# First raw-Bass version of the whole DLRM tower: embedding gather into DRAM scratch, two CIN layers as matmuls over folded and replicated products, and the three-layer top MLP

A Trainium2 kernel in raw Bass, reviewed for correctness before it was run.

## The reference

~~~python
import numpy as np
import jax
import jax.numpy as jnp
def _softmax(x, axis=-1):
    return jax.nn.softmax(x, axis=axis)
def _gelu(x):
    return jax.nn.gelu(x, approximate=True)
def _silu(x):
    return jax.nn.silu(x)
def _sigmoid(x):
    return jax.nn.sigmoid(x)
def _layernorm(x, axis=-1, eps=1e-05):
    m = jnp.mean(x, axis=axis, keepdims=True)
    v = jnp.var(x, axis=axis, keepdims=True)
    return (x - m) / jnp.sqrt(v + eps)
def _scatter_add(tgt, idx, src, axis=0):
    return tgt.at[idx].add(src)
def _segment_sum(src, seg, n):
    return jax.ops.segment_sum(src, seg, n)
kernel_name = 'mk_dlrm_tower_d1_rec_r8_eec207'
def setup_inputs(seed: int=0):
    np.random.seed(seed)
    _w = jnp.asarray
    def _rec_inputs():
        import jax
        import jax.numpy as jnp
        _tk = jax.random.key(seed)
        dense_ctx = jax.random.normal(jax.random.fold_in(_tk, 190), (1024, 16), jnp.float32)
        ids = jnp.stack([jax.random.randint(jax.random.fold_in(_tk, 200 + f), (1024,), 0, v, jnp.int32) for f, v in enumerate([1250, 12500, 12500, 125000, 125000, 12500, 125000, 1250, 1000, 12500, 1000, 12500, 1250, 1000, 12500, 1250, 1000, 12500, 1000, 1250, 1250, 1000, 1000, 12500, 1000, 1250, 1250, 1250, 1000, 1000, 1000, 1000])], axis=1)
        tbl_0 = 0.05 * jax.random.normal(jax.random.fold_in(_tk, 500 + 0), (1250, 64), jnp.float32)
        tbl_1 = 0.05 * jax.random.normal(jax.random.fold_in(_tk, 500 + 1), (12500, 64), jnp.float32)
        tbl_2 = 0.05 * jax.random.normal(jax.random.fold_in(_tk, 500 + 2), (12500, 64), jnp.float32)
        tbl_3 = 0.05 * jax.random.normal(jax.random.fold_in(_tk, 500 + 3), (125000, 64), jnp.float32)
        tbl_4 = 0.05 * jax.random.normal(jax.random.fold_in(_tk, 500 + 4), (125000, 64), jnp.float32)
        tbl_5 = 0.05 * jax.random.normal(jax.random.fold_in(_tk, 500 + 5), (12500, 64), jnp.float32)
        tbl_6 = 0.05 * jax.random.normal(jax.random.fold_in(_tk, 500 + 6), (125000, 64), jnp.float32)
        tbl_7 = 0.05 * jax.random.normal(jax.random.fold_in(_tk, 500 + 7), (1250, 64), jnp.float32)
        tbl_8 = 0.05 * jax.random.normal(jax.random.fold_in(_tk, 500 + 8), (1000, 64), jnp.float32)
        tbl_9 = 0.05 * jax.random.normal(jax.random.fold_in(_tk, 500 + 9), (12500, 64), jnp.float32)
        tbl_10 = 0.05 * jax.random.normal(jax.random.fold_in(_tk, 500 + 10), (1000, 64), jnp.float32)
        tbl_11 = 0.05 * jax.random.normal(jax.random.fold_in(_tk, 500 + 11), (12500, 64), jnp.float32)
        tbl_12 = 0.05 * jax.random.normal(jax.random.fold_in(_tk, 500 + 12), (1250, 64), jnp.float32)
        tbl_13 = 0.05 * jax.random.normal(jax.random.fold_in(_tk, 500 + 13), (1000, 64), jnp.float32)
        tbl_14 = 0.05 * jax.random.normal(jax.random.fold_in(_tk, 500 + 14), (12500, 64), jnp.float32)
        tbl_15 = 0.05 * jax.random.normal(jax.random.fold_in(_tk, 500 + 15), (1250, 64), jnp.float32)
        tbl_16 = 0.05 * jax.random.normal(jax.random.fold_in(_tk, 500 + 16), (1000, 64), jnp.float32)
        tbl_17 = 0.05 * jax.random.normal(jax.random.fold_in(_tk, 500 + 17), (12500, 64), jnp.float32)
        tbl_18 = 0.05 * jax.random.normal(jax.random.fold_in(_tk, 500 + 18), (1000, 64), jnp.float32)
        tbl_19 = 0.05 * jax.random.normal(jax.random.fold_in(_tk, 500 + 19), (1250, 64), jnp.float32)
        tbl_20 = 0.05 * jax.random.normal(jax.random.fold_in(_tk, 500 + 20), (1250, 64), jnp.float32)
        tbl_21 = 0.05 * jax.random.normal(jax.random.fold_in(_tk, 500 + 21), (1000, 64), jnp.float32)
        tbl_22 = 0.05 * jax.random.normal(jax.random.fold_in(_tk, 500 + 22), (1000, 64), jnp.float32)
        tbl_23 = 0.05 * jax.random.normal(jax.random.fold_in(_tk, 500 + 23), (12500, 64), jnp.float32)
        tbl_24 = 0.05 * jax.random.normal(jax.random.fold_in(_tk, 500 + 24), (1000, 64), jnp.float32)
        tbl_25 = 0.05 * jax.random.normal(jax.random.fold_in(_tk, 500 + 25), (1250, 64), jnp.float32)
        tbl_26 = 0.05 * jax.random.normal(jax.random.fold_in(_tk, 500 + 26), (1250, 64), jnp.float32)
        tbl_27 = 0.05 * jax.random.normal(jax.random.fold_in(_tk, 500 + 27), (1250, 64), jnp.float32)
        tbl_28 = 0.05 * jax.random.normal(jax.random.fold_in(_tk, 500 + 28), (1000, 64), jnp.float32)
        tbl_29 = 0.05 * jax.random.normal(jax.random.fold_in(_tk, 500 + 29), (1000, 64), jnp.float32)
        tbl_30 = 0.05 * jax.random.normal(jax.random.fold_in(_tk, 500 + 30), (1000, 64), jnp.float32)
        tbl_31 = 0.05 * jax.random.normal(jax.random.fold_in(_tk, 500 + 31), (1000, 64), jnp.float32)
        _rk = jax.random.fold_in(_tk, 7)
        W_top1 = 0.0693375 * jax.random.normal(jax.random.fold_in(_tk, 801), (208, 512), jnp.float32)
        W_top2 = 0.0441942 * jax.random.normal(jax.random.fold_in(_tk, 802), (512, 256), jnp.float32)
        W_top3 = 0.0625 * jax.random.normal(jax.random.fold_in(_tk, 803), (256, 1), jnp.float32)
        b_top1 = jnp.zeros((512,), jnp.float32)
        b_top2 = jnp.zeros((256,), jnp.float32)
        return (dense_ctx, ids, tbl_0, tbl_1, tbl_2, tbl_3, tbl_4, tbl_5, tbl_6, tbl_7, tbl_8, tbl_9, tbl_10, tbl_11, tbl_12, tbl_13, tbl_14, tbl_15, tbl_16, tbl_17, tbl_18, tbl_19, tbl_20, tbl_21, tbl_22, tbl_23, tbl_24, tbl_25, tbl_26, tbl_27, tbl_28, tbl_29, tbl_30, tbl_31, W_top1, b_top1, W_top2, b_top2, W_top3)
    dense_ctx, ids, tbl_0, tbl_1, tbl_2, tbl_3, tbl_4, tbl_5, tbl_6, tbl_7, tbl_8, tbl_9, tbl_10, tbl_11, tbl_12, tbl_13, tbl_14, tbl_15, tbl_16, tbl_17, tbl_18, tbl_19, tbl_20, tbl_21, tbl_22, tbl_23, tbl_24, tbl_25, tbl_26, tbl_27, tbl_28, tbl_29, tbl_30, tbl_31, W_top1, b_top1, W_top2, b_top2, W_top3 = _rec_inputs()
    def _L0_rec_setup():
        import jax, jax.numpy as jnp
        import numpy as np
        F0 = 32
        D = 64
        B = 256
        def _cin_layer(h, h0, W, b):
            Hn = h.shape[1]
            Mn = h0.shape[1]
            Wr = W.reshape(W.shape[0], Hn, Mn)
            x = jnp.einsum('bhd,bmd,ohm->bod', h, h0, Wr) + b[None, :, None]
            return jax.nn.relu(x)
        key = jax.random.key(seed)
        k1, k2, k3 = jax.random.split(key, 3)
        inputs = jax.random.normal(k1, (B, F0, D), dtype=jnp.float32)
        W1 = jax.random.normal(k2, (128, F0 * F0), dtype=jnp.float32) * (1.0 / np.sqrt(F0 * F0))
        b1 = jnp.zeros((128,), dtype=jnp.float32)
        W2 = jax.random.normal(k3, (128, 64 * F0), dtype=jnp.float32) * (1.0 / np.sqrt(64 * F0))
        b2 = jnp.zeros((128,), dtype=jnp.float32)
        return {'inputs': inputs, 'W1': W1, 'b1': b1, 'W2': W2, 'b2': b2}
    _L0_rec_all = _L0_rec_setup()
    _L0_rec_in = {k: v for k, v in _L0_rec_all.items() if k in ('W1', 'b1', 'W2', 'b2')}
    del _L0_rec_all
    return {'dense_ctx': dense_ctx, 'ids': ids, 'tbl_0': tbl_0, 'tbl_1': tbl_1, 'tbl_2': tbl_2, 'tbl_3': tbl_3, 'tbl_4': tbl_4, 'tbl_5': tbl_5, 'tbl_6': tbl_6, 'tbl_7': tbl_7, 'tbl_8': tbl_8, 'tbl_9': tbl_9, 'tbl_10': tbl_10, 'tbl_11': tbl_11, 'tbl_12': tbl_12, 'tbl_13': tbl_13, 'tbl_14': tbl_14, 'tbl_15': tbl_15, 'tbl_16': tbl_16, 'tbl_17': tbl_17, 'tbl_18': tbl_18, 'tbl_19': tbl_19, 'tbl_20': tbl_20, 'tbl_21': tbl_21, 'tbl_22': tbl_22, 'tbl_23': tbl_23, 'tbl_24': tbl_24, 'tbl_25': tbl_25, 'tbl_26': tbl_26, 'tbl_27': tbl_27, 'tbl_28': tbl_28, 'tbl_29': tbl_29, 'tbl_30': tbl_30, 'tbl_31': tbl_31, 'W_top1': W_top1, 'b_top1': b_top1, 'W_top2': W_top2, 'b_top2': b_top2, 'W_top3': W_top3, 'L0_rec_W1': _L0_rec_in['W1'], 'L0_rec_b1': _L0_rec_in['b1'], 'L0_rec_W2': _L0_rec_in['W2'], 'L0_rec_b2': _L0_rec_in['b2']}
def reference(dense_ctx, ids, tbl_0, tbl_1, tbl_2, tbl_3, tbl_4, tbl_5, tbl_6, tbl_7, tbl_8, tbl_9, tbl_10, tbl_11, tbl_12, tbl_13, tbl_14, tbl_15, tbl_16, tbl_17, tbl_18, tbl_19, tbl_20, tbl_21, tbl_22, tbl_23, tbl_24, tbl_25, tbl_26, tbl_27, tbl_28, tbl_29, tbl_30, tbl_31, W_top1, b_top1, W_top2, b_top2, W_top3, L0_rec_W1, L0_rec_b1, L0_rec_W2, L0_rec_b2):
    import jax
    import jax.numpy as jnp
    def _L0_rec_ref(inputs, W1, b1, W2, b2):
        import jax, jax.numpy as jnp
        import numpy as np
        F0 = 32
        D = 64
        B = 256
        def _cin_layer(h, h0, W, b):
            Hn = h.shape[1]
            Mn = h0.shape[1]
            Wr = W.reshape(W.shape[0], Hn, Mn)
            x = jnp.einsum('bhd,bmd,ohm->bod', h, h0, Wr) + b[None, :, None]
            return jax.nn.relu(x)
        h0 = inputs
        x1 = _cin_layer(h0, h0, W1, b1)
        next_hidden = x1[:, :64]
        direct1 = x1[:, 64:]
        direct2 = _cin_layer(next_hidden, h0, W2, b2)
        result = jnp.concatenate([direct1, direct2], axis=1)
        return jnp.sum(result, axis=-1)
    e = jnp.stack([tbl_0[ids[:, 0]], tbl_1[ids[:, 1]], tbl_2[ids[:, 2]], tbl_3[ids[:, 3]], tbl_4[ids[:, 4]], tbl_5[ids[:, 5]], tbl_6[ids[:, 6]], tbl_7[ids[:, 7]], tbl_8[ids[:, 8]], tbl_9[ids[:, 9]], tbl_10[ids[:, 10]], tbl_11[ids[:, 11]], tbl_12[ids[:, 12]], tbl_13[ids[:, 13]], tbl_14[ids[:, 14]], tbl_15[ids[:, 15]], tbl_16[ids[:, 16]], tbl_17[ids[:, 17]], tbl_18[ids[:, 18]], tbl_19[ids[:, 19]], tbl_20[ids[:, 20]], tbl_21[ids[:, 21]], tbl_22[ids[:, 22]], tbl_23[ids[:, 23]], tbl_24[ids[:, 24]], tbl_25[ids[:, 25]], tbl_26[ids[:, 26]], tbl_27[ids[:, 27]], tbl_28[ids[:, 28]], tbl_29[ids[:, 29]], tbl_30[ids[:, 30]], tbl_31[ids[:, 31]]], axis=1)
    z = _L0_rec_ref(e, L0_rec_W1, L0_rec_b1, L0_rec_W2, L0_rec_b2)
    z = z.reshape(z.shape[0], -1)
    h = jnp.concatenate([z, dense_ctx], axis=1)
    h = jnp.maximum(h @ W_top1 + b_top1, 0.0)
    h = jnp.maximum(h @ W_top2 + b_top2, 0.0)
    y = h @ W_top3
    return y
_drawn_inputs = setup_inputs
def setup_inputs(seed=0):
    import zlib
    import numpy as np
    out = dict(_drawn_inputs(seed))
    spreads = {'b_top1': (0.0, 2.0),
     'b_top2': (0.0, 2.0),
     'L0_rec_b1': (0.0, 0.326),
     'L0_rec_b2': (0.0, 0.719)}
    factors = {'tbl_0': 8.0,
     'tbl_1': 8.0,
     'tbl_2': 8.0,
     'tbl_3': 8.0,
     'tbl_4': 8.0,
     'tbl_5': 8.0,
     'tbl_6': 8.0,
     'tbl_7': 8.0,
     'tbl_8': 8.0,
     'tbl_9': 8.0,
     'tbl_10': 8.0,
     'tbl_11': 8.0,
     'tbl_12': 8.0,
     'tbl_13': 8.0,
     'tbl_14': 8.0,
     'tbl_15': 8.0,
     'tbl_16': 8.0,
     'tbl_17': 8.0,
     'tbl_18': 8.0,
     'tbl_19': 8.0,
     'tbl_20': 8.0,
     'tbl_21': 8.0,
     'tbl_22': 8.0,
     'tbl_23': 8.0,
     'tbl_24': 8.0,
     'tbl_25': 8.0,
     'tbl_26': 8.0,
     'tbl_27': 8.0,
     'tbl_28': 8.0,
     'tbl_29': 8.0,
     'tbl_30': 8.0,
     'tbl_31': 8.0,
     'L0_rec_W1': 8.0,
     'L0_rec_W2': 8.0,
     'dense_ctx': 8.0}
    for name, (base, spread) in spreads.items():
        noise = np.random.default_rng([zlib.crc32(name.encode()), seed]).standard_normal(out[name].shape)
        drawn = base * np.exp(spread * noise) if base else spread * noise
        out[name] = jnp.asarray(drawn.astype(out[name].dtype))
    for name, factor in factors.items():
        out[name] = (out[name] * factor).astype(out[name].dtype)
    return out
~~~

## The kernel

A first version; none has passed the check yet.

The kernel gathers the 32 embedding tables on GpSimd into a DRAM scratch laid out by field, with the first 16 fields repeated so that cyclic shifts become plain row offsets. CIN layer 1 uses the symmetry of the outer product: weights are folded to 528 columns, and VectorE multiplies the fields by their shifted copies. CIN layer 2 replicates the first 64 layer-1 outputs and the fields across partitions, so both layers become fp32 matmuls over chunks of 8 batch rows. A two-slot software pipeline joins SP, VectorE, TensorE and ScalarE, ScalarE sums each row with `accum_out`, and the top MLP runs at the end over two halves of the batch.

~~~python
import concourse.bass as bass
from concourse import mybir
from contextlib import ExitStack
B = 1024
F = 32
D = 64
O = 128
H = 64
DENSE = 16
HID1, HID2 = 512, 256
P = 128
CB = 8
N = CB * D
CHUNKS = B // CB
BT = B // P
PAIRS = CHUNKS // 2
PAIRS_PER_BT = P // CB // 2
WRAP = F + F // 2
ROW = B * D
SH = P // F
K1 = (F // 2) // SH
HALF = F // 2
GH, GM = 16, 8
NI, NJ = H // GH, F // GM
def build_dlrm(nc, a):
    fp32 = mybir.dt.float32
    i32 = mybir.dt.int32
    ALU = mybir.AluOpType
    ACT = mybir.ActivationFunctionType
    ctx = ExitStack()
    with ctx:
        def sb(name, shape, dt=fp32):
            return ctx.enter_context(nc.sbuf_tensor(name, shape, dt))
        def ps(name, shape):
            return ctx.enter_context(nc.psum_tensor(name, shape, fp32))
        def sem(name):
            return ctx.enter_context(nc.semaphore(name))
        emb = nc.dram_tensor("emb_rows", [WRAP, ROW], fp32, kind="Internal")
        idx = sb("idx", [P, F], i32)
        gathered = sb("gathered", [P, F, D])
        w1n = sb("w1n", [P, F * F])
        w2n = sb("w2n", [P, H * F])
        w1fold = sb("w1fold", [P, (K1 * SH) * F + HALF])
        w1T = sb("w1T", [P, K1 + 1, O])
        w2T = sb("w2T", [P, NI * NJ, O])
        bias1 = sb("bias1", [P, 1])
        bias2 = sb("bias2", [P, 1])
        ident = sb("ident", [P, P])
        h0 = [sb(f"h0_{s}", [P, N]) for s in range(2)]
        h0shift = [sb(f"h0shift_{s}", [P, K1, N]) for s in range(2)]
        h0half = [sb(f"h0half_{s}", [HALF, N]) for s in range(2)]
        prod1 = [sb(f"prod1_{s}", [P, K1, N]) for s in range(2)]
        prod1h = [sb(f"prod1h_{s}", [HALF, N]) for s in range(2)]
        x1 = [sb(f"x1_{s}", [P, N]) for s in range(2)]
        x1rep = [sb(f"x1rep_{s}", [P, NI, N]) for s in range(2)]
        h0rep = [sb(f"h0rep_{s}", [P, NJ, N]) for s in range(2)]
        prod2 = [sb(f"prod2_{s}", [P, NJ, N]) for s in range(2)]
        relu2 = sb("relu2", [P, N])
        z1 = sb("z1", [P, B])
        z2 = sb("z2", [P, B])
        dense_n = sb("dense_n", [P, BT, DENSE])
        denseT = sb("denseT", [DENSE, B])
        wt1a = sb("wt1a", [P, HID1])
        wt1b = sb("wt1b", [P, HID1])
        wt1c = sb("wt1c", [DENSE, HID1])
        wt2 = sb("wt2", [P, HID1 // P, HID2])
        wt3 = sb("wt3", [P, HID2 // P])
        bt1 = sb("bt1", [P, HID1 // P])
        bt2 = sb("bt2", [P, HID2 // P])
        hid1 = sb("hid1", [P, HID1 // P, N])
        hid2 = sb("hid2", [P, HID2 // P, N])
        y = sb("y", [1, B])
        acc1 = [ps(f"acc1_{s}", [P, N]) for s in range(2)]
        acc2 = [ps(f"acc2_{s}", [P, N]) for s in range(2)]
        tp = [ps(f"tp_{s}", [P, N]) for s in range(2)]
        weights_in = sem("weights_in")
        idx_in = sem("idx_in")
        rows_gathered = sem("rows_gathered")
        emb_stored = sem("emb_stored")
        ident_zero = sem("ident_zero")
        ident_ready = sem("ident_ready")
        weights_grouped = sem("weights_grouped")
        tp_filled = sem("tp_filled")
        tp_copied = sem("tp_copied")
        h0_in = [sem(f"h0_in_{s}") for s in range(2)]
        h0rep_in = [sem(f"h0rep_in_{s}") for s in range(2)]
        x1rep_in = [sem(f"x1rep_in_{s}") for s in range(2)]
        prod1_ready = sem("prod1_ready")
        prod2_ready = sem("prod2_ready")
        acc1_ready = sem("acc1_ready")
        prod2_used = sem("prod2_used")
        x1_ready = sem("x1_ready")
        z2_ready = sem("z2_ready")
        hid1_mm = sem("hid1_mm")
        hid1_ready = sem("hid1_ready")
        hid2_mm = sem("hid2_mm")
        hid2_ready = sem("hid2_ready")
        y_mm = sem("y_mm")
        y_ready = sem("y_ready")
        y_stored = sem("y_stored")
        WEIGHT_DMAS = 12
        w2r = prod2[0][:, :, :].rearrange("o i (j hm) -> o i j hm", j=NJ)
        transposes = [(w1fold[:, k * P:(k + 1) * P], w1T[:, k, :], P) for k in range(K1)]
        transposes += [(w1fold[:, K1 * P:K1 * P + HALF], w1T[0:HALF, K1, :], HALF)]
        transposes += [(w2r[:, i, j, :], w2T[:, NJ * i + j, :], P) for i in range(NI) for j in range(NJ)]
        transposes += [(dense_n[:, t, :], denseT[:, t * P:(t + 1) * P], DENSE) for t in range(BT)]
        def software_pipeline(eng, step):
            step(0, 0, 0, True, False)
            step(1, 0, 1, True, False)
            with eng.Fori(1, PAIRS - 1) as pair:
                step(2 * pair, pair, 0, False, False)
                step(2 * pair + 1, pair, 1, False, False)
            step(CHUNKS - 2, PAIRS - 1, 0, False, True)
            step(CHUNKS - 1, PAIRS - 1, 1, False, True)
        block = ctx.enter_context(nc.Block())
        @block.gpsimd
        def _(pool):
            nc.gpsimd.memset(ident[:, :], 0.0).then_inc(ident_zero, 1)
            pool.wait_ge(ident_zero, 1)
            nc.gpsimd.affine_select(out=ident[:, :], in_=ident[:, :], compare_op=ALU.not_equal, fill=1.0,
                                    base=0, pattern=[[-1, P]], channel_multiplier=1).then_inc(ident_ready, 1)
            with pool.Fori(0, BT) as t:
                pool.dma_start(idx[:, :], a["ids"][bass.ds(t * P, P), :]).then_inc(idx_in, 16)
                pool.wait_ge(idx_in, 16 * t + 16)
                pool.wait_ge(ident_ready, 1)
                for f in range(F):
                    nc.gpsimd.indirect_dma_start(
                        out=gathered[:, f, :], out_offset=None, in_=a[f"tbl_{f}"],
                        in_offset=bass.IndirectOffsetOnAxis(ap=idx[:, f:f + 1], axis=0)).then_inc(rows_gathered, 16)
                pool.wait_ge(rows_gathered, 16 * F * t + 16 * F)
                for f0, f1, r0 in ((0, F, 0), (0, WRAP - F, F)):
                    dst = bass.AP(emb, r0 * ROW + t * (P * D), [[D, P], [ROW, f1 - f0], [1, D]])
                    pool.dma_start(dst, gathered[:, f0:f1, :]).then_inc(emb_stored, 16)
                pool.wait_ge(emb_stored, 32 * t + 32)
        @block.sync
        def _(sp):
            sp.dma_start(w1n[:, :], a["L0_rec_W1"]).then_inc(weights_in, 16)
            sp.dma_start(w2n[:, :], a["L0_rec_W2"]).then_inc(weights_in, 16)
            sp.dma_start(bias1[:, :], a["L0_rec_b1"].rearrange("(p one) -> p one", one=1)).then_inc(weights_in, 16)
            sp.dma_start(bias2[:, :], a["L0_rec_b2"].rearrange("(p one) -> p one", one=1)).then_inc(weights_in, 16)
            sp.dma_start(dense_n[:, :, :], a["dense_ctx"].rearrange("(t p) c -> p t c", p=P)).then_inc(weights_in, 16)
            sp.dma_start(wt1a[H:P, :], a["W_top1"][0:O - H, :]).then_inc(weights_in, 16)
            sp.dma_start(wt1b[:, :], a["W_top1"][O - H:2 * O - H, :]).then_inc(weights_in, 16)
            sp.dma_start(wt1c[:, :], a["W_top1"][2 * O - H:2 * O - H + DENSE, :]).then_inc(weights_in, 16)
            sp.dma_start(wt2[:, :, :], a["W_top2"].rearrange("(k p) n -> p k n", p=P)).then_inc(weights_in, 16)
            with nc.allow_non_contiguous_dma(reason="short columns of biases"):
                sp.dma_start(wt3[:, :], a["W_top3"].rearrange("(k p) one -> p (k one)", p=P)).then_inc(weights_in, 16)
                sp.dma_start(bt1[:, :], a["b_top1"].rearrange("(k p) -> p k", p=P)).then_inc(weights_in, 16)
                sp.dma_start(bt2[:, :], a["b_top2"].rearrange("(k p) -> p k", p=P)).then_inc(weights_in, 16)
            def load_h0(col, s):
                sp.dma_start(h0[s][:, :], bass.AP(emb, col, [[0, SH], [ROW, F], [1, N]])).then_inc(h0_in[s], 16)
                for k in range(K1):
                    src = bass.AP(emb, SH * k * ROW + col, [[ROW, SH], [ROW, F], [1, N]])
                    sp.dma_start(h0shift[s][:, k, :], src).then_inc(h0_in[s], 16)
                sp.dma_start(h0half[s][:, :], bass.AP(emb, HALF * ROW + col, [[ROW, HALF], [1, N]])).then_inc(h0_in[s], 16)
            def load_h0rep(col, s):
                for j in range(NJ):
                    src = bass.AP(emb, GM * j * ROW + col, [[0, GH], [ROW, GM], [1, N]])
                    sp.dma_start(h0rep[s][:, j, :], src).then_inc(h0rep_in[s], 16)
            def replicate_x1(s):
                for i in range(NI):
                    src = x1[s][GH * i:GH * (i + 1), :].unsqueeze(1).to_broadcast([GH, GM, N])
                    sp.dma_start(x1rep[s][:, i, :], src).then_inc(x1rep_in[s], 16)
            sp.wait_ge(emb_stored, 32)
            load_h0(0, 0)
            load_h0(N, 1)
            load_h0rep(0, 0)
            load_h0rep(N, 1)
            sp.wait_ge(x1_ready, 1)
            replicate_x1(0)
            def step(c, pair, s, first, last):
                if not last:
                    col = (c + 2) * N if first else sp.snap((c + 2) * N)
                    if s == 0:
                        sp.wait_ge(emb_stored, ((pair + 1) // PAIRS_PER_BT) * 32 + 32)
                    sp.wait_ge(prod1_ready, c + 1)
                    load_h0(col, s)
                if not (last and s == 1):
                    sp.wait_ge(x1_ready, c + 2)
                    if not (first and s == 0):
                        sp.wait_ge(prod2_ready, NI * c)
                    replicate_x1(1 - s)
                if not last:
                    sp.wait_ge(prod2_ready, NI * c + NI)
                    load_h0rep(col, s)
            software_pipeline(sp, step)
            sp.wait_ge(y_ready, 2)
            sp.dma_start(a["out"].rearrange("b one -> one b"), y[:, :]).then_inc(y_stored, 16)
            sp.wait_ge(y_stored, 16)
        @block.vector
        def _(dve):
            dve.wait_ge(weights_in, 16 * WEIGHT_DMAS)
            for s in range(K1 * SH + 1):
                n0 = HALF if s == HALF else F - s
                for i0, n in ((0, n0), (n0, F - n0)):
                    if n == 0 or (s == HALF and i0):
                        continue
                    m0 = (i0 + s) % F
                    ij, ji = i0 * F + m0, m0 * F + i0
                    dst = w1fold[:, s * F + i0:s * F + i0 + n]
                    x = w1n[:, ij:ij + (n - 1) * (F + 1) + 1:F + 1]
                    if s == 0:
                        last = nc.vector.tensor_copy(dst, x)
                    else:
                        last = nc.vector.tensor_tensor(dst, x, w1n[:, ji:ji + (n - 1) * (F + 1) + 1:F + 1], ALU.add)
            for i in range(NI):
                for j in range(NJ):
                    src = w2n[:, :].rearrange("o (i hh jm) -> o i hh jm", i=NI, hh=GH)[:, i, :, GM * j:GM * (j + 1)]
                    last = nc.vector.tensor_copy(w2r[:, i, j, :].rearrange("o (hh mm) -> o hh mm", hh=GH), src)
            last.then_inc(weights_grouped, 1)
            for n, (_, dst, rows) in enumerate(transposes):
                dve.wait_ge(tp_filled, n + 1)
                nc.vector.tensor_copy(dst, tp[n % 2][0:rows, 0:P]).then_inc(tp_copied, 1)
            def products1(c, pair, s):
                dve.wait_ge(h0_in[s], 16 * (K1 + 2) * pair + 16 * (K1 + 2))
                nc.vector.tensor_tensor(prod1[s][:, :, :], h0shift[s][:, :, :],
                                        h0[s][:, :].unsqueeze(1).to_broadcast([P, K1, N]), ALU.mult)
                nc.vector.tensor_tensor(prod1h[s][:, :], h0half[s][:, :], h0[s][0:HALF, :],
                                        ALU.mult).then_inc(prod1_ready, 1)
            products1(0, 0, 0)
            def step(c, pair, s, first, last):
                if not (last and s == 1):
                    dve.wait_ge(acc1_ready, c)
                    products1(c + 1, pair + s, 1 - s)
                dve.wait_ge(h0rep_in[s], 16 * NJ * pair + 16 * NJ)
                dve.wait_ge(x1rep_in[s], 16 * NI * pair + 16 * NI)
                for i in range(NI):
                    if not (first and s == 0 and i < 2):
                        dve.wait_ge(prod2_used, NI * c + (i - 1))
                    nc.vector.tensor_tensor(prod2[i % 2][:, :, :], h0rep[s][:, :, :],
                                            x1rep[s][:, i, :].unsqueeze(1).to_broadcast([P, NJ, N]),
                                            ALU.mult).then_inc(prod2_ready, 1)
            software_pipeline(dve, step)
        @block.tensor
        def _(pe):
            pe.wait_ge(weights_in, 16 * WEIGHT_DMAS)
            pe.wait_ge(ident_ready, 1)
            pe.wait_ge(weights_grouped, 1)
            for n, (src, _, rows) in enumerate(transposes):
                if n >= 2:
                    pe.wait_ge(tp_copied, n - 1)
                nc.tensor.transpose(tp[n % 2][0:rows, 0:P], src, ident[:, :]).then_inc(tp_filled, 1)
            pe.wait_ge(tp_copied, len(transposes))
            def layer1(s):
                for k in range(K1):
                    nc.tensor.matmul(acc1[s][:, :], w1T[:, k, :], prod1[s][:, k, :], start=(k == 0), stop=False)
                nc.tensor.matmul(acc1[s][:, :], w1T[0:HALF, K1, :], prod1h[s][:, :],
                                 start=False, stop=True).then_inc(acc1_ready, 1)
            pe.wait_ge(prod1_ready, 1)
            layer1(0)
            def step(c, pair, s, first, last):
                if not (last and s == 1):
                    pe.wait_ge(prod1_ready, c + 2)
                    pe.wait_ge(x1_ready, c)
                    layer1(1 - s)
                if not first:
                    pe.wait_ge(z2_ready, c - 1)
                for i in range(NI):
                    pe.wait_ge(prod2_ready, NI * c + (i + 1))
                    for j in range(NJ):
                        mm = nc.tensor.matmul(acc2[s][:, :], w2T[:, NJ * i + j, :], prod2[i % 2][:, j, :],
                                              start=(i == 0 and j == 0), stop=(i == NI - 1 and j == NJ - 1))
                    mm.then_inc(prod2_used, 1)
            software_pipeline(pe, step)
            pe.wait_ge(x1_ready, CHUNKS)
            pe.wait_ge(z2_ready, CHUNKS)
            for half in range(2):
                cols = slice(half * N, (half + 1) * N)
                for m in range(HID1 // P):
                    n = half * (HID1 // P) + m
                    mc = slice(m * P, (m + 1) * P)
                    if n >= 2:
                        pe.wait_ge(hid1_ready, n - 1)
                    nc.tensor.matmul(acc1[m % 2][:, :], wt1b[:, mc], z2[:, cols], start=True, stop=False)
                    nc.tensor.matmul(acc1[m % 2][:, :], wt1a[H:P, mc], z1[H:P, cols], start=False, stop=False)
                    nc.tensor.matmul(acc1[m % 2][:, :], wt1c[:, mc], denseT[:, cols], start=False,
                                     stop=True).then_inc(hid1_mm, 1)
                pe.wait_ge(hid1_ready, (half + 1) * (HID1 // P))
                for m in range(HID2 // P):
                    if half:
                        pe.wait_ge(hid2_ready, half * (HID2 // P))
                    for k in range(HID1 // P):
                        mm = nc.tensor.matmul(acc2[m % 2][:, :], wt2[:, k, m * P:(m + 1) * P], hid1[:, k, :],
                                              start=(k == 0), stop=(k == HID1 // P - 1))
                    mm.then_inc(hid2_mm, 1)
                pe.wait_ge(hid2_ready, (half + 1) * (HID2 // P))
                for k in range(HID2 // P):
                    mm = nc.tensor.matmul(tp[half][0:1, :], wt3[:, k:k + 1], hid2[:, k, :],
                                          start=(k == 0), stop=(k == HID2 // P - 1))
                mm.then_inc(y_mm, 1)
        @block.scalar
        def _(act):
            def reduce_relu(acc, bias, out, z, c, ready):
                for b in range(CB):
                    cols = slice(b * D, (b + 1) * D)
                    ins = nc.scalar.activation(out[:, cols], acc[:, cols], ACT.Relu, bias=bias[:, :],
                                               accum_out=z[:, bass.ds(c * CB + b, 1)])
                ins.then_inc(ready, 1)
            act.wait_ge(weights_in, 16 * WEIGHT_DMAS)
            act.wait_ge(acc1_ready, 1)
            reduce_relu(acc1[0], bias1, x1[0], z1, 0, x1_ready)
            def step(c, pair, s, first, last):
                if not (last and s == 1):
                    act.wait_ge(acc1_ready, c + 2)
                    if not (first and s == 0):
                        act.wait_ge(x1rep_in[1 - s], 16 * NI * (pair + s))
                    reduce_relu(acc1[1 - s], bias1, x1[1 - s], z1, c + 1, x1_ready)
                act.wait_ge(prod2_used, NI * c + NI)
                reduce_relu(acc2[s], bias2, relu2, z2, c, z2_ready)
            software_pipeline(act, step)
            for half in range(2):
                for m in range(HID1 // P):
                    n = half * (HID1 // P) + m
                    act.wait_ge(hid1_mm, n + 1)
                    if half and m == 0:
                        act.wait_ge(hid2_mm, HID2 // P)
                    nc.scalar.activation(hid1[:, m, :], acc1[m % 2][:, :], ACT.Relu,
                                         bias=bt1[:, m:m + 1]).then_inc(hid1_ready, 1)
                for m in range(HID2 // P):
                    act.wait_ge(hid2_mm, half * (HID2 // P) + m + 1)
                    if half and m == 0:
                        act.wait_ge(y_mm, 1)
                    nc.scalar.activation(hid2[:, m, :], acc2[m % 2][:, :], ACT.Relu,
                                         bias=bt2[:, m:m + 1]).then_inc(hid2_ready, 1)
                act.wait_ge(y_mm, half + 1)
                nc.scalar.copy(y[0:1, half * N:(half + 1) * N], tp[half][0:1, :]).then_inc(y_ready, 1)
def kernel(**inputs):
    import numpy as _np
    import concourse.bacc as _bacc
    from concourse import mybir as _mybir
    from concourse.bass_utils import run_bass_kernel_spmd as _run
    nc = _bacc.Bacc("TRN2", target_bir_lowering=False, num_devices=1)
    arrays, aps = {}, {}
    for name, value in inputs.items():
        v = _np.ascontiguousarray(value)
        arrays[f"in_{name}"] = v
        aps[name] = nc.dram_tensor(f"in_{name}", v.shape, _mybir.dt.from_np(v.dtype), kind="ExternalInput").ap()
    aps["out"] = nc.dram_tensor("out_y", (B, 1), _mybir.dt.float32, kind="ExternalOutput").ap()
    build_dlrm(nc, aps)
    r = _run(nc, [arrays], core_ids=[0])
    return r.results[0]["out_y"]
~~~

## The check

The check is the build for the chip, then a run in the instruction-level simulator with its race detector on. The run must end, and the outputs must be finite and agree with the reference within bounds. The ways it can end:

A. it passes
B. a data race: two accesses to the same memory (SBUF, PSUM or DRAM) that nothing orders, a PSUM bank conflict among them
C. a semaphore race: a wait that different increments can meet, or an increment or clear that is not ordered with a wait and can change what the wait sees
D. deadlock or hang: instructions wait on each other for ever, whether the build finds the cycle, the simulator stops, or the run times out
E. NaN or inf turns up in an output or on the way
F. wrong values: finite, but they differ from the reference by more than the check allows
G. a read of memory that was never written or still holds another tile's data, or an access out of bounds
H. the build refuses the kernel: no space, an operand or instruction that the hardware rules do not allow, or a check of the builder such as low-precision accumulation
I. the chip stops the program with an error

## The review, before the run

**Space.** The SBUF tensors add up to about 174 KB per partition, which fits the roughly 208 KiB that the Trainium skill's SBUF page leaves usable. PSUM holds six one-bank tensors out of eight.

**Layer 1 algebra.** Shift `s` pairs field `i` with `(i+s)%F`. The slices starting at `ij` and `ji` with step `F + 1` give W[i,i+s] and W[i+s,i], including the wrapped part. The count is 32 + 15·32 + 16 = 528, the width of `w1fold`. The highest scratch row read is 12+3+31 = 46, below `WRAP` = 48, and the second store fills rows 32–47. Safe.

**Layer 2 and MLP layout.** `w2r`, `x1rep` and `h0rep` all use the partition order (hh, mm). Top-layer rows 0–63 meet `z1[H:P]`, rows 64–191 meet `z2`, and rows 192–207 meet `denseT`. This matches the reference's concatenation.

**Scratch in DRAM.** Pool waits `32 * t + 32` in every trip. SP loads chunk c+2 only after `((pair + 1) // PAIRS_PER_BT) * 32 + 32`. At pair 62 that is 256, the final count. The s=1 loads and `load_h0rep` follow the same wait. Later trips write other columns.

**h0 slots.** Each load is six DMAs, and VectorE waits for 96·pair+96. The reload waits `prod1_ready, c + 1`, so two generations are never in flight on one semaphore. `h0_in[1]` receives 1 + 63 loads for 64 waits.

**prod1 and acc1.** VectorE waits `acc1_ready, c` before rewriting chunk c-1's slot. PE waits `x1_ready, c` before reusing the bank. Safe.

**x1 and x1rep.** ScalarE waits `x1rep_in[1 - s]` for 64·(pair+s), which is the copy of chunk c-1 for either s. SP waits `prod2_ready, NI * c` before overwriting `x1rep`. Safe.

**prod2 and acc2.** Product 4c+i reuses the buffer of product 4c+i-2, and `NI * c + (i - 1)` is exactly its use count. `z2_ready, c - 1` frees acc2 from chunk c-2. The startup alias `w2r` on `prod2[0]` is released because VectorE has waited for all 29 `tp_filled` counts.

**Deadlock.** Within step c, VectorE makes prod1(c+1) before prod2(c). PE runs layer 1 before consuming prod2, and SP replicates x1(c+1) before waiting for prod2(c). Every dependence points to an earlier action, and the peeled last steps issue no loads beyond chunk 127.

**Top MLP.** `hid1_ready, n - 1` guards acc1. The second half waits `hid2_mm` before rewriting `hid1` and `y_mm` before rewriting `hid2`. PE already waited for every `tp_copied`, so `tp[half]` is free.

**Uninitialised memory.** `wt1a[0:64]` and rows 16–127 of `w1T[:, K1]` are never read. Each accumulation group opens with `start`. All arithmetic is fp32, so error should be small.

**Least trusted places.**
- `relu2` is a single discard buffer that ScalarE rewrites for every chunk. PE step c+1 waits only for z2 of chunk c-1, so no semaphore orders relu2(c) before relu2(c+1). It rests on ScalarE being strict FIFO. Nothing reads the buffer, so values cannot suffer, but a strict detector could object.
- Several DMAs pair a `[128, 512]` destination with a `[4,32,512]` or `[16,8,512]` source. Element order agrees and no SBUF side steps partitions in a later dim, but a builder that insists on equal shapes would refuse them.
- In the MLP, the K=64 matmul at partition 64 and the K=16 matmul at partition 0 write the same bank back to back from different row groups. The Trainium skill's PSUM page warns about different row tiles of one tiling mode; here the row-tile sizes differ.
- `z1[:, bass.ds(c * CB + b, 1)]` needs a register offset on `accum_out`. Its largest value inside the loop is 8·126+7 = 1015, in bounds.

No wrong count, layout error or missing cross-engine order turned up.

Chances: A 62%, B 13%, C 3%, D 4%, E 1%, F 3%, G 2%, H 11%, I 1%.

Forecast: A

## The result

The version failed with a data race.

~~~text
RaceCondition: Single-core race (core 0)
WRITE(relu2) without proper synchronization with prior op WRITE(relu2) which is Activation instruction #17, but this WRITE is only synchronized with Activation instructions through #16.
Prior Instruction I-969 : ACT Activation wait:S[prod2_used]>=4 out=[dt.float32@relu2_set:[[512, 128], [1, 64]], dt.float32@z2_set:[[1024, 128], [1, 1]]] in=[dt.float32@acc2_0_set:[[512, 128], [1, 64]], dt.float32@bias2_set:[[1, 128], [1, 1]], 1, 0] func=ActivationFunctionType.Relu 
Current Instruction I-988 : ACT Activation wait:S[prod2_used]>=8 out=[dt.float32@relu2_set:[[512, 128], [1, 64]], dt.float32@z2_set+8:[[1024, 128], [1, 1]]] in=[dt.float32@acc2_1_set:[[512, 128], [1, 64]], dt.float32@bias2_set:[[1, 128], [1, 1]], 1, 0] func=ActivationFunctionType.Relu 
  Fi
~~~

## The repair

A later version passed the same check. Against the failing version:

~~~diff
--- before.py
+++ after.py
@@ -55,7 +55,6 @@
         x1rep = [sb(f"x1rep_{s}", [P, NI, N]) for s in range(2)]
         h0rep = [sb(f"h0rep_{s}", [P, NJ, N]) for s in range(2)]
         prod2 = [sb(f"prod2_{s}", [P, NJ, N]) for s in range(2)]
-        relu2 = sb("relu2", [P, N])
         z1 = sb("z1", [P, B])
         z2 = sb("z2", [P, B])
         dense_n = sb("dense_n", [P, BT, DENSE])
@@ -75,6 +74,7 @@
         tp = [ps(f"tp_{s}", [P, N]) for s in range(2)]
         weights_in = sem("weights_in")
         idx_in = sem("idx_in")
+        tiles_begun = sem("tiles_begun")
         rows_gathered = sem("rows_gathered")
         emb_stored = sem("emb_stored")
         ident_zero = sem("ident_zero")
@@ -122,7 +122,7 @@
             with pool.Fori(0, BT) as t:
                 pool.dma_start(idx[:, :], a["ids"][bass.ds(t * P, P), :]).then_inc(idx_in, 16)
                 pool.wait_ge(idx_in, 16 * t + 16)
-                pool.wait_ge(ident_ready, 1)
+                pool.sem_inc(tiles_begun, 1)
                 for f in range(F):
                     nc.gpsimd.indirect_dma_start(
                         out=gathered[:, f, :], out_offset=None, in_=a[f"tbl_{f}"],
@@ -169,20 +169,20 @@
             sp.wait_ge(x1_ready, 1)
             replicate_x1(0)
             def step(c, pair, s, first, last):
+                if not last and s == 0:
+                    sp.wait_ge(emb_stored, ((pair + 1) // PAIRS_PER_BT) * 32 + 32)
+                if first and s == 0:
+                    sp.wait_ge(prod1_ready, 1)
+                else:
+                    sp.wait_ge(prod2_ready, NI * c)
                 if not last:
-                    col = (c + 2) * N if first else sp.snap((c + 2) * N)
-                    if s == 0:
-                        sp.wait_ge(emb_stored, ((pair + 1) // PAIRS_PER_BT) * 32 + 32)
-                    sp.wait_ge(prod1_ready, c + 1)
-                    load_h0(col, s)
+                    load_h0((c + 2) * N, s)
                 if not (last and s == 1):
                     sp.wait_ge(x1_ready, c + 2)
-                    if not (first and s == 0):
-                        sp.wait_ge(prod2_ready, NI * c)
                     replicate_x1(1 - s)
                 if not last:
                     sp.wait_ge(prod2_ready, NI * c + NI)
-                    load_h0rep(col, s)
+                    load_h0rep((c + 2) * N, s)
             software_pipeline(sp, step)
             sp.wait_ge(y_ready, 2)
             sp.dma_start(a["out"].rearrange("b one -> one b"), y[:, :]).then_inc(y_stored, 16)
@@ -306,7 +306,7 @@
                         act.wait_ge(x1rep_in[1 - s], 16 * NI * (pair + s))
                     reduce_relu(acc1[1 - s], bias1, x1[1 - s], z1, c + 1, x1_ready)
                 act.wait_ge(prod2_used, NI * c + NI)
-                reduce_relu(acc2[s], bias2, relu2, z2, c, z2_ready)
+                reduce_relu(acc2[s], bias2, acc2[s], z2, c, z2_ready)
             software_pipeline(act, step)
             for half in range(2):
                 for m in range(HID1 // P):
~~~

## Which parts matter

Each of these was run through the same check:

- only the part of the repair at lines 78 to 78 (from `rows_gathered = sem("rows_gathered")`) of the failing version: failed with a data race, as before
- only the part of the repair at lines 185 to 185 (from `load_h0rep(col, s)`) of the failing version: failed with a data race, as before
- only the part of the repair at lines 309 to 309 (from `reduce_relu(acc2[s], bias2, relu2, z2, c, z2_ready)`) of the failing version: passed the check

## Why

The fault is one discard buffer, declared as `relu2 = sb("relu2", [P, N])` and written by `reduce_relu(acc2[s], bias2, relu2, z2, c, z2_ready)`. Each call issues eight activations that write columns `b * D` to `(b + 1) * D` of `relu2`. The eight slices of one chunk are disjoint. The next chunk writes the same eight slices again, and no wait proves that the earlier writes have completed.

The numbers in the message can be counted out:
- The prologue `reduce_relu(acc1[0], bias1, x1[0], z1, 0, x1_ready)` is Activation #1–#8.
- Step 0 reduces chunk 1 into `x1[1]`, which is #9–#16.
- Step 0 then reduces chunk 0 into `relu2`, which is #17–#24. So #17 is slice 0 of chunk 0. Its wait of `prod2_used` at 4 and its `z2` offset of 0 agree.
- The current instruction waits `prod2_used` at 8, reads `acc2_1` and writes `z2` at offset 8. That is slice 0 of chunk 1.

Next, what ScalarE's waits before chunk 1 prove about ScalarE's own past:
- `acc1_ready` at 3 comes from PE's step 1, which waited `x1_ready` at 1. That covers #8.
- `x1rep_in[0]` at 64 comes from SP's copy after `x1_ready` at 1. That also covers #8.
- `prod2_used` at 8 needs VectorE's products of chunk 1. These need `x1rep_in[1]` at 64, which SP starts after `x1_ready` at 2. That covers #16.

The increment attached to the `relu2` writes is `z2_ready`. (`x1_ready` at 3, raised by the later #32, would cover them too, but none of these waits passes through it.) PE skips the `z2_ready` wait in steps 0 and 1 (`if not first:`). ScalarE never waits on it. Hence "only synchronized with Activation instructions through #16", with #17 left uncovered.

The peeled start only makes this the first place. In a later step c+1, PE waits `z2_ready` at c. That proves chunks up to c-1, while the conflicting write belongs to chunk c. By the code, the same gap recurs for every pair of neighbouring chunks.

The decisive repair line is `reduce_relu(acc2[s], bias2, acc2[s], z2, c, z2_ready)`. Run alone, it passed the check. It sends the unwanted full-width result back into the PSUM bank being read, so each activation overwrites the slice it reads.

That bank alternates with `s`, so ScalarE writes it again only at chunk c+2. PE's step c+2 waits `z2_ready` at c+1, which proves that chunk c's reduction is done, and then fills the bank. ScalarE waits for that fill through `prod2_used`. The first matmul of the group uses `start`, so what ScalarE left there is overwritten. This cures the missing order by moving the write under a handshake that already existed; it does not hide the access from the checker.

Removing the `relu2` declaration is only cleaning up. Adding the `tiles_begun` declaration alone and changing `load_h0rep(col, s)` alone each failed with a data race, as before. The `sem_inc` in place of the `ident_ready` wait and the rearranged waits in SP's step were not run alone. They are not needed to pass this check, since the one line passes without them.

Two `relu2` slots chosen by `s` should also be ordered, by the same `z2_ready` chain (not run). The runs do not show why the other lines were changed.

## On a chip

Probably only the checker objects: no instruction reads `relu2`, so whichever write lands last, `z2` and the output are unaffected. This rests on the code; no run on a chip is shown.

## The review in hindsight

The review found the exact buffer and the exact gap, put it first among its least trusted places, and then forecast A with 13% on B.

The wrong step is the small weight given to a remark that was itself right: "It rests on ScalarE being strict FIFO. Nothing reads the buffer, so values cannot suffer, but a strict detector could object." Queue order was taken as nearly good enough, and harmless values were weighed against a check that runs a race detector. That detector asks whether the earlier write is known to be complete, whether or not anyone reads it. The closing line, "No wrong count, layout error or missing cross-engine order turned up", then left same-engine order out of the verdict.

The kernel itself gave a hint. GpSimd's `memset` of `ident` increments `ident_zero`, and the same engine executes `pool.wait_ge(ident_zero, 1)` before its `affine_select`. The author there treats same-engine order as needing a semaphore.

Following `prod2_used` at 8 back through `x1rep_in[1]` to `x1_ready` at 2 would have shown coverage ending at Activation #16, one short of the first `relu2` write. The review's other safety findings agree with the one-line run that passed.

## What to carry to other kernels

Check scratch outputs that nobody reads as carefully as real ones: a single discard buffer rewritten each trip by one engine (TensorE's matmuls apart) still needs proof that its earlier write has completed. Trace the engine's waits back to its own last completed instruction; issue order is not that proof. The Trainium skill's page "VectorE: DVE Perf Modes" likewise reports stale same-engine reads where no semaphore stood between two operations. A discard output can sometimes go into a buffer whose reuse is already guarded, as the one-line repair did with `acc2[s]`; check that nothing still needs what that buffer holds.
